# A change to a kernel

A Trainium2 kernel in Tile for eight cores. Each change is traced through the code before it is run; then its result is given, and at the end why.

## The inputs

From the reference program:

~~~python
kernel_name = 'mk_perceiver_d1_seqx_r2_0ef1a9'
~~~

The reference program's inputs, by name, type and shape, before any split over the cores:

~~~text
x: bfloat16 [1, 512, 512]
ctx_1024: bfloat16 [1, 8192, 512]
L0_xattn_Wq: bfloat16 [512, 512]
L0_xattn_bq: bfloat16 [512]
L0_xattn_Wk: bfloat16 [512, 512]
L0_xattn_bk: bfloat16 [512]
L0_xattn_Wv: bfloat16 [512, 512]
L0_xattn_bv: bfloat16 [512]
L0_xattn_We: bfloat16 [512, 512]
L0_xattn_be: bfloat16 [512]
L0_attn_W_qkva: bfloat16 [1536, 512]
L0_attn_gamma: bfloat16 [512]
L0_ffn_gate_w: bfloat16 [16, 512]
L0_ffn_w1: bfloat16 [16, 512, 512]
L0_ffn_w2: bfloat16 [16, 512, 512]
L0_ffn_shared_gu: bfloat16 [1024, 512]
L0_ffn_shared_down: bfloat16 [512, 512]
~~~

## The kernel

This version passes the check below.

~~~python
import concourse.bass as bass
import concourse.tile as tile
from concourse import mybir
BF = mybir.dt.bfloat16
F32 = mybir.dt.float32
I32 = mybir.dt.int32
ACT = mybir.ActivationFunctionType
ALU = mybir.AluOpType
AX = mybir.AxisListType
GROUPS = [list(range(8))]
SCALE = 1.0 / (32.0 ** 0.5)
LN_EPS = 1e-5
BIG = 1e26
MAGIC = float(0x5F3759DF)
TINY = LN_EPS * 1e-24 / 512.0
def input_shard_spec():
    every = ("core_a", "core_b", "hbm")
    return {
        "ctx_1024": (None, every, None),
        "L0_ffn_w1": (every, None, None),
        "L0_ffn_w2": (every, None, None),
    }
def kernel(tc, ins, outs):
    nc = tc.nc
    out = outs[0]
    pid = nc.partition_id()
    with tc.sbuf_pool(name="sb", bufs=1) as sb, \
            tc.psum_pool(name="ps", bufs=1, reuse_waits="tile") as psp, \
            tc.sbuf_pool(name="pp", bufs=6) as pp, \
            tc.manual_schedule():
        kept = {}
        def T(shape, dt, name):
            key = (name, *shape)
            if key not in kept:
                kept[key] = sb.tile(shape, dt, name=name)
            return kept[key]
        names = [0]
        def bank(b, shape=(128, 512)):
            names[0] += 1
            return psp.tile(list(shape), F32, name=f"b{names[0]}", offset=b * 2048)
        ring = [7]
        turn = [0]
        def ps_tile():
            turn[0] += 1
            return bank(ring[turn[0] % len(ring)])
        x = ins["x"][0]
        ctx = ins["ctx_1024"][0]
        xt = [T([128, 2, 512], BF, f"xt{c}") for c in range(2)]
        ctxT = [T([128, 4, 512], BF, f"ctxT{h}") for h in range(2)]
        wq = T([128, 4, 512], BF, "wq")
        wk = T([128, 4, 512], BF, "wk")
        wv = T([128, 4, 512], BF, "wv")
        we = T([128, 4, 512], BF, "we")
        w1T = [T([128, 4, 512], BF, f"w1T{e}") for e in range(2)]
        w2T = [T([128, 4, 512], BF, f"w2T{e}") for e in range(2)]
        wqg = T([128, 4, 1536], BF, "wqkvaT")
        guT = T([128, 4, 1024], BF, "guT")
        dnT = T([128, 4, 512], BF, "dnT")
        gwT = T([128, 4, 16], BF, "gwT")
        def wslice(key, lo, hi):
            return ins[key][:, lo:hi].rearrange("(k p) e -> p k e", p=128)
        def xload(c):
            nc.sync.dma_start(out=xt[c][:], in_=x[c * 256:(c + 1) * 256, :].rearrange("(q p) d -> p q d", p=128))
        xload(0)
        xload(1)
        nc.scalar.dma_start(out=wk[:, :, 0:128], in_=wslice("L0_xattn_Wk", 0, 128))
        nc.sync.dma_start_transpose(out=ctxT[0][:], in_=ctx[0:512, :])
        nc.scalar.dma_start(out=wv[:, :, 0:128], in_=wslice("L0_xattn_Wv", 0, 128))
        nc.scalar.preload_act_table_set("natural_log_exp_and_others")
        nc.sync.dma_start(out=wq[:, :, 0:128], in_=wslice("L0_xattn_Wq", 0, 128))
        nc.sync.dma_start_transpose(out=ctxT[1][:], in_=ctx[512:1024, :])
        for w, key in ((wq, "L0_xattn_Wq"), (wk, "L0_xattn_Wk"), (wv, "L0_xattn_Wv")):
            nc.sync.dma_start(out=w[:, :, 128:512], in_=wslice(key, 128, 512))
        nc.sync.dma_start(out=we[:], in_=wslice("L0_xattn_We", 0, 512))
        nc.sync.dma_start_transpose(out=wqg[:], in_=ins["L0_attn_W_qkva"][:, :])
        nc.sync.dma_start_transpose(out=gwT[:], in_=ins["L0_ffn_gate_w"][:, :])
        nc.sync.dma_start_transpose(out=guT[:], in_=ins["L0_ffn_shared_gu"][:, :])
        for e in range(2):
            nc.sync.dma_start_transpose(out=w1T[e][:], in_=ins["L0_ffn_w1"][e])
        nc.sync.dma_start_transpose(out=dnT[:], in_=ins["L0_ffn_shared_down"][:, :])
        for e in range(2):
            nc.sync.dma_start_transpose(out=w2T[e][:], in_=ins["L0_ffn_w2"][e])
        identb = T([128, 128], BF, "identb")
        nc.gpsimd.memset(identb[:], 1.0)
        nc.gpsimd.affine_select(out=identb[:], in_=identb[:], pattern=[[-1, 128]], compare_op=ALU.is_equal,
                                fill=0.0, base=0, channel_multiplier=1)
        braw = T([16, 128], BF, "braw")
        for i, key in enumerate(("L0_xattn_bq", "L0_xattn_be", "L0_attn_gamma", "L0_xattn_bv")):
            nc.gpsimd.dma_start(out=braw[4 * i:4 * i + 4, :], in_=ins[key][:].rearrange("(k p) -> k p", p=128))
        bcol = T([128, 16], F32, "bcol")
        bq, be, gam = (bcol[:, 4 * i:4 * i + 4] for i in range(3))
        bvh = T([128, 4], BF, "bvh")
        be2 = T([128, 4], F32, "be2")
        ones = T([128, 128], BF, "ones")
        nc.vector.memset(ones[:], 1.0 / 512.0)
        kT = T([128, 4, 1024], BF, "kT")
        qT = T([128, 4, 2, 256], BF, "qT")
        vaug = T([128, 8, 16, 33], BF, "vaug")
        nc.vector.memset(vaug[:, :, :, 32:33], 1.0)
        carry = [T([128, 4, 17], F32, f"carry{c}") for c in range(2)]
        nc.vector.memset(carry[0][:], 0.0)
        sel2 = T([128, 2, 32], BF, "sel2")
        nc.gpsimd.memset(sel2[:], 0.0)
        sel = sel2[:, 0, 0:16]
        own = T([128, 16], BF, "own")
        nc.gpsimd.tensor_copy(own[:], identb[:, bass.ds(pid * 16, 16)])
        def make_sel():
            self32 = T([128, 16], F32, "self32")
            nc.vector.tensor_reduce(out=self32[:], in_=identb[:].rearrange("p (r a) -> p a r", a=16), axis=AX.X, op=ALU.add)
            nc.vector.tensor_copy(sel, self32[:])
            nc.vector.tensor_copy(sel2[:, 1, 16:32], self32[:])
        epsb = T([128, 1], F32, "epsb")
        nc.vector.memset(epsb[:], LN_EPS)
        def warm(n, t):
            for i in range(n):
                nc.tensor.matmul(t[:, 0:128], lhsT=ones[:], rhs=ones[:], start=True, stop=True)
        def bc(ap, n=4):
            return ap.unsqueeze(1).to_broadcast([128, n, ap.shape[-1]])
        def rsqrt(out_, v, n, tag, eng=nc.vector):
            t = T([128, n], F32, "nr" + tag)
            eng.tensor_scalar(out=out_.bitcast(I32), in0=v.bitcast(I32), scalar1=-0.5, scalar2=MAGIC,
                              op0=ALU.mult, op1=ALU.add)
            for _ in range(2):
                eng.tensor_tensor(out=t[:], in0=out_, in1=out_, op=ALU.mult)
                if eng is nc.vector:
                    eng.scalar_tensor_tensor(out=t[:], in0=t[:], scalar=-0.5, in1=v, op0=ALU.mult, op1=ALU.mult)
                    eng.scalar_tensor_tensor(out=out_, in0=t[:], scalar=1.5, in1=out_, op0=ALU.add, op1=ALU.mult)
                else:
                    eng.tensor_tensor(out=t[:], in0=t[:], in1=v, op=ALU.mult)
                    eng.tensor_scalar(out=t[:], in0=t[:], scalar1=-0.5, scalar2=1.5, op0=ALU.mult, op1=ALU.add)
                    eng.tensor_tensor(out=out_, in0=out_, in1=t[:], op=ALU.mult)
        def biases(t):
            nc.tensor.matmul(t[:, 0:16], lhsT=braw[:], rhs=identb[0:16, 0:16], start=True, stop=True)
            nc.vector.tensor_copy(bcol[:], t[:, 0:16])
            nc.vector.tensor_copy(bvh[:], bcol[:, 12:16])
        xn0 = [T([128, 2, 512], BF, f"xn0_{c}") for c in range(2)]
        xc = [T([128, 4, 256], BF, f"xc{c}") for c in range(2)]
        mv = [T([128, 2, 2], F32, f"mv{c}") for c in range(2)]
        rstd = [T([128, 2], F32, f"rstd{c}") for c in range(2)]
        def x_stats(c, q):
            st = T([128, 2, 6], F32, f"bn{c}")
            nc.vector.bn_stats(out=st[:, q, :], in_=xt[c][:, q, :])
            nc.vector.bn_aggr(out=mv[c][:, q, :], in_=st[:, q, :])
        def x_rstd(c):
            nc.scalar.activation(rstd[c][:], mv[c][:, :, 1], ACT.Ln, bias=epsb[:])
            nc.scalar.activation(rstd[c][:], rstd[c][:], ACT.Exp, scale=-0.5)
        def x_norm(c):
            for q in range(2):
                nc.vector.tensor_scalar(out=xn0[c][:, q, :], in0=xt[c][:, q, :], scalar1=mv[c][:, q, 0:1],
                                        scalar2=rstd[c][:, q:q + 1], op0=ALU.subtract, op1=ALU.mult)
        def x_turn(c, half, t, eng="dve"):
            for i in range(2):
                m = 2 * half + i
                for q in range(2):
                    nc.tensor.matmul(t[:, i * 256 + q * 128:i * 256 + (q + 1) * 128], lhsT=xn0[c][:, q, m * 128:(m + 1) * 128],
                                     rhs=identb[:], start=(i == 0 and q == 0), stop=(i == 1 and q == 1))
            dst = xc[c][:, 2 * half:2 * half + 2, :].rearrange("p m t -> p (m t)")
            if eng == "act":
                nc.scalar.activation(dst, t, ACT.Identity)
            else:
                nc.vector.tensor_copy(dst, t)
        def q_proj(pairs, t):
            for i, (c, g) in enumerate(pairs):
                for k in range(4):
                    nc.tensor.matmul(t[:, i * 256:(i + 1) * 256], lhsT=wq[:, k, g * 128:(g + 1) * 128], rhs=xc[c][:, k, :],
                                     start=(i == 0 and k == 0), stop=(i == len(pairs) - 1 and k == 3))
            for i, (c, g) in enumerate(pairs):
                nc.vector.tensor_scalar(out=qT[:, g, c, :], in0=t[:, i * 256:(i + 1) * 256], scalar1=bq[:, g:g + 1], scalar2=None,
                                        op0=ALU.add)
        def k_proj(g, h, t, eng="dve"):
            for k in range(4):
                nc.tensor.matmul(t, lhsT=wk[:, k, g * 128:(g + 1) * 128], rhs=ctxT[h][:, k, :], start=(k == 0), stop=(k == 3))
            dst = kT[:, g, h * 512:(h + 1) * 512]
            if eng == "act":
                nc.scalar.activation(dst, t, ACT.Identity)
            else:
                nc.vector.tensor_copy(dst, t)
        def v_proj(g, h, t):
            for i in range(4):
                for k in range(4):
                    nc.tensor.matmul(t[:, i * 128:(i + 1) * 128], lhsT=ctxT[h][:, k, i * 128:(i + 1) * 128],
                                     rhs=wv[:, k, g * 128:(g + 1) * 128], start=(i == 0 and k == 0), stop=(i == 3 and k == 3))
            nc.vector.tensor_copy(vaug[:, 4 * h:4 * h + 4, 4 * g:4 * g + 4, 0:32],
                                  t.rearrange("p (i h e) -> p i h e", i=4, h=4))
        r1 = [[T([128, 2, 2, 128], BF, f"r1_{c}_{g}") for g in range(4)] for c in range(2)]
        r2 = [T([128, 8, 16], F32, f"r2_{c}") for c in range(2)]
        r3 = [T([128, 8, 4, 32], BF, f"r3_{c}") for c in range(2)]
        rw = [T([128, 2, 16], F32, f"rw_{c}") for c in range(2)]
        r4 = [[T([128, 512], BF, f"r4_{c}_{q}") for q in range(2)] for c in range(2)]
        r5 = [[T([128, 512], BF, f"r5_{c}_{q}") for q in range(2)] for c in range(2)]
        every = [t for c in range(2) for t in (*r1[c], r2[c], r3[c], rw[c], *r4[c], *r5[c])]
        def scores(i, c, g, ktp, safe=False):
            ts = [bank(2 * ((2 * i + pr) % 3), (128, 2, 2, 256)) for pr in range(2)]
            for kt in range(2):
                for pr in range(2):
                    for hh in range(2):
                        j = 2 * pr + hh
                        ko = (2 * ktp + kt) * 128
                        nc.tensor.matmul(ts[pr][:, hh, kt, :], lhsT=kT[32 * j:32 * j + 32, g, ko:ko + 128],
                                         rhs=qT[32 * j:32 * j + 32, g, c, :], start=not safe or kt == 0, stop=not safe)
            if safe:
                for j in range(4):
                    for kt in range(2):
                        nc.tensor.matmul(ts[j // 2][:, j % 2, kt, :], lhsT=pick[32 * j:32 * j + 32, 4 * g + j, :],
                                         rhs=mT[c][32 * j:32 * j + 32, :],
                                         start=False, stop=kt == 1)
            ps = []
            for pr in range(2):
                p = pp.tile([128, 2, 2, 256], BF, name="P")
                nc.scalar.activation(p[:], ts[pr][:], ACT.Exp, scale=SCALE)
                ps.append(p)
            return ps
        def av(g, ktp, pr, p, acc):
            for kt in range(2):
                for hh in range(2):
                    j = 2 * pr + hh
                    for qc in range(2):
                        first = ktp == 0 and pr == 0 and kt == 0 and hh == 0 and qc == 0
                        last = ktp == 3 and pr == 1 and kt == 1 and hh == 1 and qc == 1
                        nc.tensor.matmul(acc[:, qc, j, :], lhsT=p[:, hh, kt, qc * 128:(qc + 1) * 128],
                                         rhs=vaug[:, 2 * ktp + kt, 4 * g + j, :], start=first, stop=last)
        def finish_group(c, g, acc, cc, sems):
            ob = T([128, 2, 2, 128], BF, f"ob{c}_{g}")
            dst = ob[:, :, 1, :].rearrange("p q (h e) -> p q h e", e=32)
            if g == 3:
                sb4 = T([128, 2, 4, 1], F32, f"sb4_{c}_{g}")
                nc.vector.tensor_copy(sb4[:], acc[:, :, :, 32:33])
            nc.vector.tensor_copy(ob[:, :, 0, :].rearrange("p q (h e) -> p q h e", e=32), acc[:, :, :, 0:32])
            if g == 3 and c == 1:
                nc.scalar.activation(dst, sb4[:].to_broadcast([128, 2, 4, 32]), ACT.Identity)
            elif g == 3:
                nc.vector.tensor_copy(dst, sb4[:].to_broadcast([128, 2, 4, 32]))
            else:
                sb4 = T([128, 2, 4, 1], BF, f"sb4_{c}_{g}")
                nc.vector.tensor_copy(sb4[:], acc[:, :, :, 32:33])
                nc.gpsimd.tensor_copy(dst, sb4[:].to_broadcast([128, 2, 4, 32]))
            inc = cc.remote_dma_broadcast_einops(
                r1[c][g][:].rearrange("p q v e -> p (q v e)"), ob[:].rearrange("p q v e -> p (q v e)"),
                remote_sem=sems[max(g - 2, 0)], rearrange="R (S a) f -> S (R a) f")
            if g == 3:
                cc.wait_inc(sems[1], inc, acquire=[r1[c][3][:]])
            elif g == 2:
                cc.wait_inc(sems[0], 3 * inc, acquire=[r1[c][i][:] for i in range(3)])
        an = [T([128, 4, 32], BF, f"an{c}") for c in range(2)]
        u = [T([128, 4, 32], F32, f"u{c}") for c in range(2)]
        X = [{}, {}]
        def merge(c, gs):
            n = len(gs)
            po = ps_tile()
            for i, g in enumerate(gs):
                r = r1[c][g]
                for v in range(2):
                    for q in range(2):
                        o = (v * n + i) * 32 + 16 * q
                        nc.tensor.matmul(po[:, o:o + 16], lhsT=r[:, q, v, :], rhs=sel,
                                         start=(i == 0 and q == 0 and v == 0), stop=(i == n - 1 and q == 1 and v == 1))
            w = n * 32
            rs = T([128, w], F32, f"rS{c}_{gs[0]}")
            sl = slice(gs[0], gs[-1] + 1)
            nc.vector.reciprocal(rs[:], po[:, w:2 * w])
            nc.vector.tensor_tensor(out=an[c][:, sl, :].rearrange("p g t -> p (g t)"), in0=po[:, 0:w], in1=rs[:], op=ALU.mult)
            nc.vector.tensor_tensor(out=u[c][:, sl, :].rearrange("p g t -> p (g t)"), in0=po[:, w:2 * w], in1=rs[:], op=ALU.max)
        xb = [T([128, 4, 2, 16], F32, f"xb{c}") for c in range(2)]
        xbc = [T([128, 4, 32], F32, f"xbc{c}") for c in range(2)]
        xbh = T([128, 4, 2, 32], BF, "xbh")
        wem = T([128, 4, 128], BF, "wem")
        def own_x(t):
            for m in range(4):
                for k in range(4):
                    nc.tensor.matmul(t[:, 256 + m:257 + m], lhsT=we[:, k, m * 128:(m + 1) * 128], rhs=bvh[:, k:k + 1],
                                     start=(m == 0 and k == 0), stop=False)
            for c in range(2):
                for m in range(4):
                    for q in range(2):
                        o = ((c * 4 + m) * 2 + q) * 16
                        nc.tensor.matmul(t[:, o:o + 16], lhsT=xt[c][:, q, m * 128:(m + 1) * 128], rhs=own[:],
                                         start=False, stop=(o == 240))
            nc.vector.tensor_tensor(out=be2[:], in0=t[:, 256:260], in1=be, op=ALU.add)
            for c in range(2):
                nc.vector.tensor_tensor(out=xb[c][:].rearrange("p m q a -> p m (q a)"),
                                        in0=t[:, c * 128:(c + 1) * 128].rearrange("p (m s) -> p m s", m=4),
                                        in1=be2[:].unsqueeze(2).to_broadcast([128, 4, 32]), op=ALU.add)
                nc.vector.tensor_copy(xbh[:, :, c, :], xb[c][:].rearrange("p m q a -> p m (q a)"))
        def centre_x(t):
            for m in range(4):
                nc.tensor.matmul(t[:, 0:64], lhsT=ones[:], rhs=xbh[:, m].rearrange("p c t -> p (c t)"), start=(m == 0), stop=(m == 3))
            for c in range(2):
                nc.vector.tensor_tensor(out=xbc[c][:], in0=xb[c][:].rearrange("p m q a -> p m (q a)"),
                                        in1=bc(t[:, c * 32:(c + 1) * 32]), op=ALU.subtract)
        def we_mean(g):
            s = T([128, 1], F32, f"wes{g}")
            nc.vector.tensor_reduce(out=s[:], in_=we[:, g, :], axis=AX.X, op=ALU.add)
            nc.vector.tensor_scalar(out=wem[:, g, :], in0=s[:].to_broadcast([128, 128]), scalar1=-1.0 / 512.0, scalar2=None,
                                    op0=ALU.mult)
        eps2 = {}
        for tag, val in (("a", TINY * 2.0 ** 42), ("f", LN_EPS)):
            eps2[tag] = T([128, 1], F32, "eps2" + tag)
            nc.vector.memset(eps2[tag][:], val)
        ln21 = T([128, 1], F32, "ln21")
        nc.vector.memset(ln21[:], 21.0 * 0.6931471805599453)
        def out_proj(c, gs, xp, first, last):
            for g in gs:
                for m in range(4):
                    wm = we[:, g, m * 128:(m + 1) * 128]
                    a = an[c][:, g, :]
                    nc.tensor.matmul(xp[:, m * 32:(m + 1) * 32], lhsT=wm, rhs=a, start=(first and g == gs[0] and m == 0), stop=False)
                    nc.tensor.matmul(xp[:, m * 32:(m + 1) * 32], lhsT=wem[:, g, :], rhs=a, start=False, stop=(last and m == 3 and g == gs[-1]))
        def out_plain(c, xq):
            for g in range(4):
                for m in range(4):
                    nc.tensor.matmul(xq[:, m * 32:(m + 1) * 32], lhsT=we[:, g, m * 128:(m + 1) * 128], rhs=an[c][:, g, :],
                                     start=(g == 0 and m == 0), stop=(g == 3 and m == 3))
        def v3(ap):
            return ap.rearrange("p (m t) -> p m t", m=4)
        def inv_std(c, tag, st):
            rs = T([128, 32], F32, f"rs{tag}{c}")
            if c == 0:
                v = T([128, 32], F32, f"v{tag}{c}")
                nc.vector.tensor_scalar(out=v[:], in0=st[:, 0:32], scalar1=0.0 if tag == "a" else LN_EPS, scalar2=TINY,
                                        op0=ALU.add, op1=ALU.max)
                rsqrt(rs[:], v[:], 32, f"{tag}{c}")
            else:
                up = 2.0 ** 42 if tag == "a" else 1.0
                nc.scalar.activation(rs[:], st[:, 0:32], ACT.Ln, scale=up, bias=eps2[tag][:])
                nc.scalar.activation(rs[:], rs[:], ACT.Exp, scale=-0.5, bias=ln21[:] if tag == "a" else 0.0)
            return rs
        def square_mean(c, tag, d):
            sq = T([128, 4, 32], BF, f"sq{tag}{c}")
            nc.vector.tensor_tensor(out=sq[:], in0=d[:], in1=d[:], op=ALU.mult)
            X[c]["sq" + tag] = sq
        def mean_mm(*srcs):
            st = ps_tile()
            for i in range(4 * len(srcs)):
                nc.tensor.matmul(st[:, 0:32], lhsT=ones[:], rhs=srcs[i // 4][:, i % 4], start=(i == 0), stop=(i == 4 * len(srcs) - 1))
            return st
        def s1_first(c, gs, t=None):
            X[c]["xp"] = ps_tile() if t is None else t
            out_proj(c, gs, X[c]["xp"], True, gs[-1] == 3)
        def s1_last(c):
            d = X[c]["d"] = T([128, 4, 32], F32, f"d{c}")
            nc.vector.tensor_tensor(out=d[:], in0=v3(X[c]["xp"][:, 0:128]), in1=xbc[c][:], op=ALU.add)
            square_mean(c, "a", d)
        def s2(c):
            d = X[c]["d"]
            st = mean_mm(X[c]["sqa"])
            rs = inv_std(c, "a", st)
            xn = X[c]["xn"] = T([128, 4, 32], BF, f"xn{c}")
            nc.vector.scalar_tensor_tensor(out=xn[:], in0=bc(rs[:]), scalar=TINY ** -0.5, in1=d[:], op0=ALU.min, op1=ALU.mult)
        def s2_x1(c):
            x1 = X[c]["x1"] = T([128, 4, 32], F32, f"x1_{c}")
            xq = ps_tile()
            out_plain(c, xq)
            nc.vector.tensor_tensor(out=x1[:], in0=v3(xq[:, 0:128]), in1=xb[c][:].rearrange("p m q a -> p m (q a)"), op=ALU.add)
        def s3(c, cc, sems):
            for _ in s3_parts(c, cc, sems):
                pass
        def s3_parts(c, cc, sems):
            xn = X[c]["xn"]
            if len(ring) > 2:
                ha, hv, hq = (ps_tile()[:, 0:128] for _ in range(3))
            else:
                hp = ps_tile()
                ha, hv, hq = (hp[:, i * 128:(i + 1) * 128] for i in range(3))
            for j, (h, e0) in enumerate(((ha, 8), (hv, 4), (hq, 0))):
                if j == 2 and c == 0:
                    yield
                for i in range(4):
                    for k in range(4):
                        lone = len(ring) > 2
                        nc.tensor.matmul(h[:, i * 32:(i + 1) * 32], lhsT=wqg[:, k, (e0 + i) * 128:(e0 + i + 1) * 128], rhs=xn[:, k, :],
                                         start=(i == 0 and k == 0 and (lone or j == 0)),
                                         stop=(i == 3 and k == 3 and (lone or j == 2)))
            tz = T([128, 4, 2, 16], F32, f"tz{c}")
            a, a0 = az[c], a0z[c]
            ypl = T([128, 2, 128], F32, f"ypl{c}")
            pl, yl = ypl[:, 0, :], ypl[:, 1, :]
            tv = tz[:].rearrange("p m q t -> p (m q) t")
            nc.scalar.activation(tz[:].rearrange("p m q t -> p (m q t)"), ha, ACT.Tanh, scale=0.5)
            nc.vector.tensor_scalar(out=a[:, :, 1:16], in0=tv[:, :, 1:16], scalar1=0.5, scalar2=0.5, op0=ALU.mult, op1=ALU.add)
            nc.vector.tensor_scalar(out=a0[:, :, 0:1], in0=tv[:, :, 0:1], scalar1=0.5, scalar2=0.5, op0=ALU.mult, op1=ALU.add)
            a2 = a[:].rearrange("p s t -> p (s t)")
            nc.vector.tensor_tensor_scan(out=yl, data0=a2, data1=hv,
                                         initial=0.0, op0=ALU.mult, op1=ALU.add)
            nc.vector.tensor_tensor_scan(out=pl, data0=a2, data1=a0[:].rearrange("p s t -> p (s t)"),
                                         initial=0.0, op0=ALU.mult, op1=ALU.add)
            cy = T([128, 16], F32, f"cy{c}")
            nc.vector.tensor_copy(cy[:], ypl[:].rearrange("p v (s t) -> p (v s) t", t=16)[:, :, 15])
            inc = cc.remote_dma_broadcast_einops(r2[c][:], cy[:], remote_sem=sems[2], repeat="R p f -> S p R f")
            cc.wait_inc(sems[2], inc, acquire=[r2[c][:]])
            X[c]["gate"] = pl, yl, hq
        def s3_tail(c):
            pl, yl, hq = X[c]["gate"]
            nc.vector.tensor_tensor(out=yl, in0=yl, in1=hq, op=ALU.mult)
            nc.vector.tensor_tensor(out=pl, in0=pl, in1=hq, op=ALU.mult)
            X[c]["pl"], X[c]["yl"] = pl, yl
        def s3_add(c):
            yl = X[c]["yl"]
            nc.vector.tensor_tensor(out=yl, in0=yl, in1=X[c]["x1"][:].rearrange("p m t -> p (m t)"), op=ALU.add)
            ylh = X[c]["ylh"] = T([128, 4, 32], BF, f"ylh{c}")
            nc.vector.tensor_copy(ylh[:], v3(yl))
            if c == 1:
                nc.vector.tensor_copy(yaz[1][:, :, 0], carry[0][:, :, 16])
        def s4(c):
            pa, ya = paz[c], yaz[c]
            rr = r2[c][:].rearrange("p r (v m q) -> p v m q r", v=2, m=4, q=2)
            nc.vector.tensor_copy(pa[:, :, 1:17].rearrange("p m (q r) -> p m q r", q=2), rr[:, 0])
            nc.vector.tensor_copy(ya[:, :, 1:17].rearrange("p m (q r) -> p m q r", q=2), rr[:, 1])
            nc.vector.tensor_tensor_scan(out=carry[c][:].rearrange("p m s -> p (m s)"),
                                         data0=pa[:].rearrange("p m s -> p (m s)"),
                                         data1=ya[:].rearrange("p m s -> p (m s)"),
                                         initial=0.0, op0=ALU.mult, op1=ALU.add)
            x2 = X[c]["x2"] = T([128, 4, 32], F32, f"x2_{c}")
            mine = carry[c][:, :, 0:16].rearrange("p m (q r) -> p m q r", q=2)[:, :, :, bass.ds(pid, 1)]
            x2h = X[c]["x2h"] = T([128, 4, 32], BF, f"x2h{c}")
            for dst in (x2h, x2):
                nc.vector.tensor_tensor(out=dst[:].rearrange("p m (q t) -> p m q t", q=2),
                                        in0=X[c]["pl"].rearrange("p (m q t) -> p m q t", m=4, q=2),
                                        in1=mine.to_broadcast([128, 4, 2, 16]), op=ALU.mult)
            nc.vector.tensor_tensor(out=x2[:], in0=x2[:], in1=v3(X[c]["yl"]), op=ALU.add)
        def s5(c, between=lambda: None):
            x2 = X[c]["x2"]
            mt = mean_mm(X[c]["ylh"], X[c]["x2h"])
            between()
            d3 = X[c]["d3"] = T([128, 4, 32], F32, f"d{c}")
            nc.vector.tensor_tensor(out=d3[:], in0=x2[:], in1=bc(mt[:, 0:32]), op=ALU.subtract)
            square_mean(c, "f", d3)
        def s6(c, cc, sems, between=lambda: None):
            d3 = X[c]["d3"]
            st = mean_mm(X[c]["sqf"])
            between()
            rs = inv_std(c, "f", st)
            xf = X[c]["xf"] = T([128, 4, 32], F32, f"xf{c}")
            xh = X[c]["xh"] = T([128, 4, 32], BF, f"xh{c}")
            nc.vector.tensor_tensor(out=xh[:], in0=d3[:], in1=bc(rs[:]), op=ALU.mult)
            inc = cc.remote_dma_broadcast_einops(r3[c][:].rearrange("p r m t -> p r (m t)"), xh[:].rearrange("p m t -> p (m t)"),
                                                 remote_sem=sems[3], repeat="R p f -> S p R f")
            cc.wait_inc(sems[3], inc, acquire=[r3[c][:]])
            nc.vector.tensor_tensor(out=xf[:], in0=d3[:], in1=bc(rs[:]), op=ALU.mult)
        def s7_router(c, t=None):
            xf = X[c]["xf"]
            lg = ps_tile() if t is None else t
            for k in range(4):
                nc.tensor.matmul(lg[0:32, 0:16], lhsT=xf[:, k, :], rhs=gwf[:, k, :], start=(k == 0), stop=(k == 3))
            t8 = T([32, 8], F32, f"t8{c}")
            lgs = T([32, 16], F32, f"lgs{c}")
            nc.vector.tensor_copy(lgs[:], lg[0:32, 0:16])
            nc.vector.max(out=t8[:], in_=lgs[:])
            nm = T([32, 1], F32, f"nm{c}")
            nc.vector.tensor_scalar(out=nm[:], in0=t8[:, 0:1], scalar1=-1.0, scalar2=None, op0=ALU.mult)
            ex = T([32, 16], F32, f"ex{c}")
            X[c]["router"] = lgs, t8, nm, ex
        def s7_exp(c):
            lgs, t8, nm, ex = X[c]["router"]
            nc.scalar.activation(ex[:], lgs[:], ACT.Exp, bias=nm[:])
        def s7_weights(c, cc, sems):
            lgs, t8, nm, ex = X[c]["router"]
            wt = T([32, 16], F32, f"wt{c}")
            ws = T([32, 1], F32, f"ws{c}")
            nc.vector.scalar_tensor_tensor(out=wt[:], in0=lgs[:], scalar=t8[:, 3:4], in1=ex[:], op0=ALU.is_ge, op1=ALU.mult)
            nc.vector.tensor_reduce(out=ws[:], in_=wt[:], axis=AX.X, op=ALU.add)
            nc.vector.reciprocal(ws[:], ws[:])
            nc.vector.tensor_scalar(out=wt[:], in0=wt[:], scalar1=ws[:, 0:1], scalar2=None, op0=ALU.mult)
            inc = cc.remote_dma_broadcast_einops(rw[c][:], wt[:], remote_sem=sems[4], repeat="R (q a) f -> S (R a) q f",
                                                 sizes={"a": 16})
            cc.wait_inc(sems[4], inc, acquire=[rw[c][:]])
        def s7_shared(c, t=None):
            xh = X[c]["xh"]
            gp = ps_tile() if t is None else t
            for i in range(8):
                for k in range(4):
                    nc.tensor.matmul(gp[:, i * 32:(i + 1) * 32], lhsT=guT[:, k, i * 128:(i + 1) * 128], rhs=xh[:, k, :],
                                     start=(i == 0 and k == 0), stop=(i == 7 and k == 3))
            X[c]["gp"] = gp
        def s7_sh(c):
            gp = X[c]["gp"]
            sg = T([128, 128], F32, f"sg{c}")
            sh = X[c]["sh"] = T([128, 4, 32], BF, f"sh{c}")
            nc.scalar.activation(sg[:], gp[:, 0:128], ACT.Silu)
            nc.vector.tensor_tensor(out=sh[:].rearrange("p m t -> p (m t)"), in0=sg[:], in1=gp[:, 128:256], op=ALU.mult)
        def s8(c, n, t=None, part=(0, 1)):
            e, i2 = divmod(n, 2)
            if n == 0:
                X[c]["hid"] = T([128, 2, 4, 256], BF, f"hid{c}")
            if part[0] == 0:
                X[c]["h", n] = ps_tile() if t is None else t
            h = X[c]["h", n]
            for i in part:
                for k in range(4):
                    io = (2 * i2 + i) * 128
                    nc.tensor.matmul(h[:, i * 256:(i + 1) * 256], lhsT=w1T[e][:, k, io:io + 128],
                                     rhs=r3[c][:, :, k, :].rearrange("p r (q a) -> p q r a", a=16),
                                     start=(i == 0 and k == 0), stop=(i == 1 and k == 3))
        def s8_hid(c, n):
            e, i2 = divmod(n, 2)
            nc.scalar.activation(X[c]["hid"][:, e, 2 * i2:2 * i2 + 2].rearrange("p i t -> p (i t)"), X[c]["h", n][:], ACT.Silu)
        def s9_w(c):
            wmy = X[c]["wmy"] = T([128, 2, 2], F32, f"wmy{c}")
            nc.vector.tensor_copy(wmy[:], rw[c][:, :, bass.ds(pid * 2, 2)])
        def s9(c, q, e, lo=0, hi=4):
            hid = X[c]["hid"]
            if lo == 0:
                X[c]["o", q, e] = ps_tile()
            o = X[c]["o", q, e]
            for i in range(lo, hi):
                nc.tensor.matmul(o[:], lhsT=hid[:, e, i, 128 * q:128 * q + 128], rhs=w2T[e][:, i, :],
                                 start=(i == 0), stop=(i == 3))
        def s9_halves(c, q, cc, sems):
            hid = X[c]["hid"]
            pt = T([128, 512], BF, f"pt{c}_{q}")
            for h in range(2):
                o = ps_tile()
                sl = slice(256 * h, 256 * h + 256)
                for i in range(4):
                    nc.tensor.matmul(o[:, 0:256], lhsT=hid[:, 1, i, 128 * q:128 * q + 128], rhs=w2T[1][:, i, sl],
                                     start=(i == 0), stop=(i == 3))
                nc.vector.scalar_tensor_tensor(out=pt[:, sl], in0=o[:, 0:256], scalar=X[c]["wmy"][:, q, 1:2],
                                               in1=X[c]["o0", q][:, sl], op0=ALU.mult, op1=ALU.add)
            s9_out(c, q, pt, cc, sems)
        def s9_scale(c, q):
            o0 = X[c]["o0", q] = pp.tile([128, 512], F32, name="s")
            nc.scalar.activation(o0[:], X[c]["o", q, 0][:], ACT.Identity, scale=X[c]["wmy"][:, q, 0:1])
        def s9_send(c, q, cc, sems):
            pt = T([128, 512], BF, f"pt{c}_{q}")
            nc.vector.scalar_tensor_tensor(out=pt[:], in0=X[c]["o", q, 1][:], scalar=X[c]["wmy"][:, q, 1:2],
                                           in1=X[c]["o0", q][:], op0=ALU.mult, op1=ALU.add)
            s9_out(c, q, pt, cc, sems)
        def s9_out(c, q, pt, cc, sems):
            inc = cc.remote_dma_broadcast_einops(r4[c][q][:], pt[:], remote_sem=sems[5 + q], rearrange="R (S a) f -> S (R a) f")
            cc.wait_inc(sems[5 + q], inc, acquire=[r4[c][q][:]])
        def s10(c):
            dp = ps_tile()
            for m in range(4):
                for i in range(4):
                    nc.tensor.matmul(dp[:, m * 32:(m + 1) * 32], lhsT=dnT[:, i, m * 128:(m + 1) * 128], rhs=X[c]["sh"][:, i, :],
                                     start=(m == 0 and i == 0), stop=(m == 3 and i == 3))
            X[c]["dp"] = dp
        def s10_add(c):
            dp, x3 = X[c]["dp"], X[c]["x2"]
            nc.vector.tensor_tensor(out=x3[:], in0=x3[:], in1=v3(dp[:, 0:128]), op=ALU.add)
            hi = X[c]["hi"] = T([128, 4, 32], BF, f"hi{c}")
            lo = X[c]["lo"] = T([128, 4, 32], BF, f"lo{c}")
            eng = nc.vector if c else nc.gpsimd
            eng.tensor_copy(hi[:], x3[:])
            eng.tensor_tensor(out=lo[:], in0=x3[:], in1=hi[:], op=ALU.subtract)
        def s10_res(c):
            t = ps_tile()
            for m in range(4):
                for part in ("hi", "lo"):
                    nc.tensor.matmul(t[0:32, m * 128:(m + 1) * 128], lhsT=X[c][part][:, m, :], rhs=identb[:],
                                     start=(m == 0 and part == "hi"), stop=(m == 3 and part == "lo"))
            res = X[c]["res"] = T([32, 512], F32, f"res{c}")
            nc.scalar.activation(res[:], t[0:32, :], ACT.Identity)
        def s11_ready(c, q, halves):
            X[c]["fp", q] = halves
            for h, t in enumerate(halves):
                for m in range(2):
                    for part in ("hi", "lo"):
                        nc.tensor.matmul(t[0:16, m * 128:(m + 1) * 128], lhsT=X[c][part][:, 2 * h + m, 16 * q:16 * q + 16],
                                         rhs=identb[:], start=(m == 0 and part == "hi"), stop=False)
        def s11_sum(c, q, cc, sems):
            fo = T([16, 512], BF, f"fs{c}_{q}")
            for h, t in enumerate(X[c]["fp", q]):
                sl = slice(256 * h, 256 * h + 256)
                nc.tensor.matmul(t[0:16, 0:256], lhsT=sel, rhs=r4[c][q][:, sl], start=False, stop=True)
                if h:
                    nc.vector.tensor_copy(fo[:, sl], t[0:16, 0:256])
                else:
                    nc.scalar.activation(fo[:, sl], t[0:16, 0:256], ACT.Identity)
            s11_out(c, q, fo[:], cc, sems)
        def s11(c, q, cc, sems):
            fp = ps_tile()
            fo = T([32, 512], BF, f"fo{c}_{q}")
            nc.tensor.matmul(fp[0:32, :], lhsT=sel2[:, q, :], rhs=r4[c][q][:], start=True, stop=True)
            nc.vector.tensor_tensor(out=fo[:], in0=fp[0:32, :], in1=X[c]["res"][:], op=ALU.add)
            s11_out(c, q, fo[16 * q:16 * q + 16, :], cc, sems)
        def s11_out(c, q, fo, cc, sems):
            inc = cc.remote_dma_broadcast_einops(r5[c][q][:], fo, remote_sem=sems[7 + q], repeat="R a f -> S (R a) f")
            cc.wait_inc(sems[7 + q], inc, acquire=[r5[c][q][:]])
            nc.sync.dma_start(out=out[0, c * 256 + q * 128:c * 256 + (q + 1) * 128, :], in_=r5[c][q][:])
        okb = [T([128, 128], BF, f"ok{c}") for c in range(2)]
        cnt = T([128, 1], F32, "cnt")
        rc = T([128, 8], F32, "rc")
        flag = T([128, 1], I32, "flag")
        def guard(c):
            nc.gpsimd.tensor_scalar(out=okb[c][:], in0=u[c][:].rearrange("p g t -> p (g t)"), scalar1=BIG, scalar2=None,
                                    op0=ALU.is_le)
        def guard_send(cc, sem):
            t = ps_tile()
            for c in range(2):
                nc.tensor.matmul(t[:, 0:128], lhsT=ones[:], rhs=okb[c][:], start=c == 0, stop=c == 1)
            junk = T([128, 128], F32, "junk")
            nc.scalar.activation(junk[:], t[:, 0:128], ACT.Identity, accum_out=cnt[:])
            inc = cc.remote_dma_broadcast_einops(rc[:].unsqueeze(2), cnt[:], remote_sem=sem, repeat="R p f -> S p R f")
            cc.wait_inc(sem, inc, acquire=[rc[:]])
        def guard_read():
            n = 8
            while n > 1:
                n //= 2
                nc.gpsimd.tensor_tensor(out=rc[:, 0:n], in0=rc[:, 0:n], in1=rc[:, n:2 * n], op=ALU.add)
            nc.gpsimd.tensor_scalar(out=flag[:], in0=rc[:, 0:1], scalar1=511.9, scalar2=None, op0=ALU.is_lt)
        def row_max(cc, sem):
            mx = T([128, 4, 16], F32, "mx")
            gm = T([128, 64], F32, "gm")
            m2 = T([128, 2], F32, "m2")
            hl = T([128, 4, 4, 2, 16], BF, "hl")
            for cq in range(4):
                c, qc = divmod(cq, 2)
                for hd in range(16):
                    g, j = divmod(hd, 4)
                    for h in range(2):
                        t = ps_tile()
                        nc.tensor.matmul(t[:], lhsT=qT[32 * j:32 * j + 32, g, c, qc * 128:(qc + 1) * 128],
                                         rhs=kT[32 * j:32 * j + 32, g, h * 512:(h + 1) * 512], start=True, stop=True)
                        nc.vector.tensor_reduce(out=m2[:, h:h + 1], in_=t[:], axis=AX.X, op=ALU.max)
                    nc.vector.tensor_tensor(out=mx[:, cq, hd:hd + 1], in0=m2[:, 0:1], in1=m2[:, 1:2], op=ALU.max)
            inc = cc.remote_dma_broadcast_einops(rm[:], mx[:].rearrange("p c h -> p (c h)"), remote_sem=sem,
                                                 repeat="R p f -> S p R f")
            cc.wait_inc(sem, inc, acquire=[rm[:]])
            nc.vector.tensor_reduce(out=gm[:], in_=rm[:].rearrange("p r f -> p f r"), axis=AX.X, op=ALU.max)
            g3 = gm[:].rearrange("p (c h) -> p c h", c=4)
            for j in range(4):
                nc.vector.tensor_copy(hl[:, :, j, 0, :], g3)
                nc.vector.tensor_tensor(out=hl[:, :, j, 1, :], in0=g3, in1=hl[:, :, j, 0, :], op=ALU.subtract)
            for cq in range(4):
                c, qc = divmod(cq, 2)
                t = ps_tile()
                nc.tensor.matmul(t[:, 0:128], lhsT=hl[:, cq].rearrange("p j v h -> p (j v h)"), rhs=identb[:], start=True, stop=True)
                nc.vector.tensor_copy(mT[c][:, qc * 128:(qc + 1) * 128], t[:, 0:128])
            nc.vector.tensor_scalar(out=pick, in0=sel.unsqueeze(2).to_broadcast([128, 16, 128]), scalar1=-1.0, scalar2=None,
                                    op0=ALU.mult)
        rm = T([128, 8, 64], F32, "rm")
        mT = [T([128, 256], BF, f"mT{c}") for c in range(2)]
        pick = wq[:].rearrange("p k (h e) -> p (k h) e", e=128)
        gwf = T([128, 4, 16], F32, "gwf")
        az, a0z, paz, yaz = ([T(sh, F32, f"{n}{c}") for c in range(2)] for n, sh in
                             (("az", [128, 8, 16]), ("a0z", [128, 8, 16]), ("paz", [128, 4, 17]), ("yaz", [128, 4, 17])))
        for t in (*az, *a0z, *paz, *yaz):
            nc.gpsimd.memset(t[:], 0.0)
        beside = dict(enumerate((
            (v_proj, 0, 0), (k_proj, 0, 1), (v_proj, 0, 1), (q_proj, [(1, 0), (0, 1)]),
            (k_proj, 1, 0), (v_proj, 1, 0), (k_proj, 1, 1), (v_proj, 1, 1), (q_proj, [(0, 2), (0, 3)]),
            (k_proj, 2, 0), (k_proj, 2, 1), (v_proj, 2, 0), (v_proj, 2, 1), (k_proj, 3, 0), (k_proj, 3, 1),
            (v_proj, 3, 0), (v_proj, 3, 1), (q_proj, [(1, 1), (1, 2)]), (q_proj, [(1, 3)]), (own_x,), (centre_x,))))
        order = [(0, 0), (1, 0), (0, 1), (0, 2), (0, 3), (1, 1), (1, 2), (1, 3)]
        steps = [(c, g, ktp) for c, g in order for ktp in range(4)]
        wt_ = bank(6)
        x_stats(0, 0)
        x_stats(0, 1)
        x_rstd(0)
        x_stats(1, 0)
        x_norm(0)
        x_stats(1, 1)
        warm(55, wt_)
        x_turn(0, 0, bank(0)[:])
        x_turn(0, 1, bank(1)[:], eng="act")
        x_rstd(1)
        biases(bank(2))
        k_proj(0, 0, bank(4)[:], eng="act")
        x_norm(1)
        q_proj([(0, 0)], bank(3))
        x_turn(1, 0, bank(5)[:])
        x_turn(1, 1, bank(4)[:])
        for k in range(4):
            nc.gpsimd.tensor_scalar(out=wqg[:, k, :], in0=wqg[:, k, :], scalar1=gam[:, k:k + 1], scalar2=None, op0=ALU.mult)
        nc.gpsimd.tensor_copy(gwf[:], gwT[:])
        with tc.collective(replica_groups=GROUPS, shared_outs=[t[:] for t in (rc, *every)], sems=19) as cc:
            sems = [cc.sems[0:9], cc.sems[9:18]]
            P = {}
            acc = {}
            def do_av(i, pr):
                c, g, ktp = steps[i]
                if (c, g) not in acc:
                    acc[c, g] = bank(6, (128, 2, 4, 33))
                av(g, ktp, pr, P[i][pr], acc[c, g])
                if ktp == 3 and pr == 1:
                    finish_group(c, g, acc[c, g], cc, sems[c])
            s0, s1 = sems
            gates = s3_parts(0, cc, s0)
            plan = [
                (43, lambda: merge(0, [0, 1, 2])),
                (45, lambda: merge(0, [3])),
                (46, lambda: (s1_first(0, [0, 1, 2, 3]), s1_last(0))),
                (48, lambda: s2(0)),
                (51.5, lambda: next(gates)),
                (53, lambda: next(gates, None)),
                (54, lambda: s3_tail(0)),
                (57, lambda: (s2_x1(0), s3_add(0), s4(0))),
                (59.5, lambda: s5(0)),
                (61, lambda: s6(0, cc, s0)),
                (62, lambda: warm(10, bank(7))),
                (63, lambda: merge(1, [0, 1])),
                (64, lambda: (merge(1, [2]), s7_router(0, bank(2)), s7_shared(0, bank(3)))),
            ]
            dve = {14: make_sel, 16: lambda: we_mean(0), 17: lambda: we_mean(1), 18: lambda: we_mean(2), 19: lambda: we_mean(3)}
            n = len(steps)
            ring[:] = [6]
            def place(h):
                while plan and plan[0][0] <= h:
                    plan.pop(0)[1]()
            for i in range(n + 1):
                if i < n:
                    c, g, ktp = steps[i]
                    P[i] = scores(i, c, g, ktp)
                    place(2 * i - 0.5)
                if i >= 1:
                    do_av(i - 1, 0)
                turned = i >= 1 and steps[i - 1][2] == 3
                if turned:
                    do_av(i - 1, 1)
                if i == 3:
                    nc.scalar.preload_act_table_set("exp_and_others")
                if i in beside:
                    fn, *args = beside[i]
                    fn(*args, ps_tile()[:])
                else:
                    place(2 * i)
                if i == 0:
                    ring[:] = [7]
                if i >= 1 and not turned:
                    do_av(i - 1, 1)
                place(2 * i + 1)
                if i in dve:
                    dve[i]()
            assert not plan
            LN, SILU = "natural_log_exp_and_others", "silu_and_others"
            ring[:] = [4, 5, 0, 1, 2, 3]
            turn[0] = -1
            s7_exp(0)
            nc.scalar.preload_act_table_set(LN)
            s1_first(1, [0, 1, 2], bank(6))
            merge(1, [3])
            guard(0)
            guard(1)
            s8(0, 0, part=(0,))
            out_proj(1, [3], X[1]["xp"], False, True)
            s1_last(1)
            s8(0, 0, part=(1,))
            s8(0, 1, bank(7), part=(0,))
            s2(1)
            nc.scalar.preload_act_table_set(SILU)
            s8(0, 1, part=(1,))
            s8(0, 2, part=(0,))
            s7_weights(0, cc, s0)
            ring[:] = [2, 4, 0]
            turn[0] = -1
            s3(1, cc, s1)
            ring[:] = [6, 2, 4, 5, 3, 0, 1, 7]
            turn[0] = -1
            s8_hid(0, 0)
            s8_hid(0, 1)
            s7_sh(0)
            s2_x1(1)
            s8(0, 2, part=(1,))
            s3_tail(1)
            s3_add(1)
            s8_hid(0, 2)
            s8(0, 3)
            s8_hid(0, 3)
            s10(0)
            nc.scalar.preload_act_table_set(LN)
            s9(0, 0, 0)
            s4(1)
            s9_w(0)
            s10_add(0)
            s9_scale(0, 0)
            s9(0, 0, 1, 0, 2)
            s5(1, lambda: (s9(0, 0, 1, 2, 4), s9(0, 1, 0, 0, 1)))
            guard_send(cc, cc.sems[18])
            s6(1, cc, s1, lambda: s9(0, 1, 0, 1, 4))
            s9_send(0, 0, cc, s0)
            s7_router(1)
            s7_shared(1)
            s7_exp(1)
            nc.scalar.preload_act_table_set(SILU)
            s7_weights(1, cc, s1)
            s9_scale(0, 1)
            s9(0, 1, 1)
            s9_send(0, 1, cc, s0)
            s7_sh(1)
            s10_res(0)
            s8(1, 0)
            s8_hid(1, 0)
            guard_read()
            s8(1, 1)
            s8_hid(1, 1)
            s8(1, 2)
            s8_hid(1, 2)
            s11(0, 0, cc, s0)
            s8(1, 3)
            s8_hid(1, 3)
            s9_w(1)
            s9(1, 0, 0)
            s9_scale(1, 0)
            s9(1, 1, 0)
            s9_scale(1, 1)
            s9(1, 0, 1)
            s9_send(1, 0, cc, s1)
            s9_halves(1, 1, cc, s1)
            s10(1)
            s10_add(1)
            s11(0, 1, cc, s0)
            s11_ready(1, 0, [ps_tile(), ps_tile()])
            s11_ready(1, 1, [ps_tile(), ps_tile()])
            s11_sum(1, 0, cc, s1)
            s11_sum(1, 1, cc, s1)
        redo = nc.values_load(flag[0:1, 0:1], min_val=0, max_val=1, skip_runtime_bounds_check_because="a comparison's result")
        with tc.If(redo > 0):
            with tc.collective(replica_groups=GROUPS, shared_outs=[t[:] for t in (rm, *every)], sems=19) as cc:
                sems = [cc.sems[0:9], cc.sems[9:18]]
                ring[:] = [7]
                row_max(cc, cc.sems[18])
                for c in range(2):
                    sm = sems[c]
                    X[c] = {}
                    for g in range(4):
                        ac = bank(6, (128, 2, 4, 33))
                        for ktp in range(4):
                            ps = scores(ktp, c, g, ktp, safe=True)
                            for pr in range(2):
                                av(g, ktp, pr, ps[pr], ac)
                        finish_group(c, g, ac, cc, sm)
                    ring[:] = [0, 1, 2, 3, 4, 5]
                    merge(c, [0, 1, 2, 3])
                    s1_first(c, [0, 1, 2, 3])
                    s1_last(c)
                    s2(c)
                    s2_x1(c)
                    s3(c, cc, sm)
                    s3_tail(c)
                    s3_add(c)
                    s4(c)
                    s5(c)
                    s6(c, cc, sm)
                    s7_shared(c)
                    s7_sh(c)
                    s7_router(c)
                    s7_exp(c)
                    s7_weights(c, cc, sm)
                    s9_w(c)
                    for n in range(4):
                        s8(c, n)
                        s8_hid(c, n)
                    for q in range(2):
                        for e in range(2):
                            s9(c, q, e)
                        s9_scale(c, q)
                        s9_send(c, q, cc, sm)
                    s10(c)
                    s10_add(c)
                    s10_res(c)
                    for q in range(2):
                        s11(c, q, cc, sm)
                    ring[:] = [7]
~~~

## The check

Each version is built for the chip and then run in the instruction-level simulator with its race detector on. The run must end, and the outputs must be finite and agree with the reference within bounds. A version can fail by a data race, a semaphore race, a deadlock, NaN or inf, wrong values, a read of memory that it has not written, or a refusal by the build. The simulator fills memory that was never written with NaN and refuses most reads of bytes that still belong to an earlier tile. Tile gives a tile its slot at its first write; tiles of one tag take their slots in the order in which the code first writes them, while other ready work may be reordered; a deadlock over slots is found when the kernel is built.

## Change 1, to the kernel above

~~~diff
--- before.py
+++ after.py
@@ -244,9 +244,9 @@
         an = [T([128, 4, 32], BF, f"an{c}") for c in range(2)]
         u = [T([128, 4, 32], F32, f"u{c}") for c in range(2)]
         X = [{}, {}]
-        def merge(c, gs):
+        def merge(c, gs, late=False, t=None):
             n = len(gs)
-            po = ps_tile()
+            po = ps_tile() if t is None else t
             for i, g in enumerate(gs):
                 r = r1[c][g]
                 for v in range(2):
@@ -259,7 +259,11 @@
             sl = slice(gs[0], gs[-1] + 1)
             nc.vector.reciprocal(rs[:], po[:, w:2 * w])
             nc.vector.tensor_tensor(out=an[c][:, sl, :].rearrange("p g t -> p (g t)"), in0=po[:, 0:w], in1=rs[:], op=ALU.mult)
-            nc.vector.tensor_tensor(out=u[c][:, sl, :].rearrange("p g t -> p (g t)"), in0=po[:, w:2 * w], in1=rs[:], op=ALU.max)
+            def merge_u():
+                nc.vector.tensor_tensor(out=u[c][:, sl, :].rearrange("p g t -> p (g t)"), in0=po[:, w:2 * w], in1=rs[:], op=ALU.max)
+            if late:
+                return merge_u
+            merge_u()
         xb = [T([128, 4, 2, 16], F32, f"xb{c}") for c in range(2)]
         xbc = [T([128, 4, 32], F32, f"xbc{c}") for c in range(2)]
         xbh = T([128, 4, 2, 32], BF, "xbh")
@@ -477,19 +481,19 @@
             sh = X[c]["sh"] = T([128, 4, 32], BF, f"sh{c}")
             nc.scalar.activation(sg[:], gp[:, 0:128], ACT.Silu)
             nc.vector.tensor_tensor(out=sh[:].rearrange("p m t -> p (m t)"), in0=sg[:], in1=gp[:, 128:256], op=ALU.mult)
-        def s8(c, n, t=None, part=(0, 1)):
+        def s8(c, n, t=None, lo=0, hi=8):
             e, i2 = divmod(n, 2)
-            if n == 0:
+            if n == 0 and lo == 0:
                 X[c]["hid"] = T([128, 2, 4, 256], BF, f"hid{c}")
-            if part[0] == 0:
+            if lo == 0:
                 X[c]["h", n] = ps_tile() if t is None else t
             h = X[c]["h", n]
-            for i in part:
-                for k in range(4):
-                    io = (2 * i2 + i) * 128
-                    nc.tensor.matmul(h[:, i * 256:(i + 1) * 256], lhsT=w1T[e][:, k, io:io + 128],
-                                     rhs=r3[c][:, :, k, :].rearrange("p r (q a) -> p q r a", a=16),
-                                     start=(i == 0 and k == 0), stop=(i == 1 and k == 3))
+            for ik in range(lo, hi):
+                i, k = divmod(ik, 4)
+                io = (2 * i2 + i) * 128
+                nc.tensor.matmul(h[:, i * 256:(i + 1) * 256], lhsT=w1T[e][:, k, io:io + 128],
+                                 rhs=r3[c][:, :, k, :].rearrange("p r (q a) -> p q r a", a=16),
+                                 start=(ik == 0), stop=(ik == 7))
         def s8_hid(c, n):
             e, i2 = divmod(n, 2)
             nc.scalar.activation(X[c]["hid"][:, e, 2 * i2:2 * i2 + 2].rearrange("p i t -> p (i t)"), X[c]["h", n][:], ACT.Silu)
@@ -687,9 +691,9 @@
                 (57, lambda: (s2_x1(0), s3_add(0), s4(0))),
                 (59.5, lambda: s5(0)),
                 (61, lambda: s6(0, cc, s0)),
-                (62, lambda: warm(10, bank(7))),
-                (63, lambda: merge(1, [0, 1])),
-                (64, lambda: (merge(1, [2]), s7_router(0, bank(2)), s7_shared(0, bank(3)))),
+                (61.5, lambda: X[1].update(mu=merge(1, [0, 1], late=True))),
+                (62, lambda: warm(10, bank(2))),
+                (64, lambda: (merge(1, [2], t=bank(1)), s7_router(0, bank(2)), s7_shared(0, bank(3)))),
             ]
             dve = {14: make_sel, 16: lambda: we_mean(0), 17: lambda: we_mean(1), 18: lambda: we_mean(2), 19: lambda: we_mean(3)}
             n = len(steps)
@@ -728,45 +732,44 @@
             s7_exp(0)
             nc.scalar.preload_act_table_set(LN)
             s1_first(1, [0, 1, 2], bank(6))
+            X[1]["mu"]()
+            s8(0, 0, hi=4)
             merge(1, [3])
             guard(0)
             guard(1)
-            s8(0, 0, part=(0,))
             out_proj(1, [3], X[1]["xp"], False, True)
             s1_last(1)
-            s8(0, 0, part=(1,))
-            s8(0, 1, bank(7), part=(0,))
+            s8(0, 0, lo=4)
+            s8(0, 1, bank(7), hi=2)
             s2(1)
             nc.scalar.preload_act_table_set(SILU)
-            s8(0, 1, part=(1,))
-            s8(0, 2, part=(0,))
+            s8(0, 1, lo=2)
+            s8(0, 2, hi=2)
             s7_weights(0, cc, s0)
-            ring[:] = [2, 4, 0]
+            ring[:] = [2, 5, 0]
             turn[0] = -1
             s3(1, cc, s1)
             ring[:] = [6, 2, 4, 5, 3, 0, 1, 7]
             turn[0] = -1
             s8_hid(0, 0)
             s8_hid(0, 1)
-            s7_sh(0)
             s2_x1(1)
-            s8(0, 2, part=(1,))
+            s8(0, 2, lo=2)
             s3_tail(1)
             s3_add(1)
             s8_hid(0, 2)
             s8(0, 3)
             s8_hid(0, 3)
-            s10(0)
             nc.scalar.preload_act_table_set(LN)
             s9(0, 0, 0)
             s4(1)
+            s7_sh(0)
             s9_w(0)
-            s10_add(0)
             s9_scale(0, 0)
-            s9(0, 0, 1, 0, 2)
-            s5(1, lambda: (s9(0, 0, 1, 2, 4), s9(0, 1, 0, 0, 1)))
+            s5(1, lambda: s9(0, 0, 1, 0, 3))
+            s10(0)
+            s6(1, cc, s1, lambda: (s9(0, 0, 1, 3, 4), s10_add(0), s9(0, 1, 0), s10_res(0)))
             guard_send(cc, cc.sems[18])
-            s6(1, cc, s1, lambda: s9(0, 1, 0, 1, 4))
             s9_send(0, 0, cc, s0)
             s7_router(1)
             s7_shared(1)
@@ -777,7 +780,6 @@
             s9(0, 1, 1)
             s9_send(0, 1, cc, s0)
             s7_sh(1)
-            s10_res(0)
             s8(1, 0)
             s8_hid(1, 0)
             guard_read()
~~~

### Trace

1. The hunks in order.
   - `merge` gains `late` and `t`. The last DVE op, `u[c] = max(po[w:2w], rs)`, becomes a closure, returned when `late`.
   - `s8` takes `lo, hi` over eight (i, k) pairs instead of `part`. `hid` is created when `n == 0 and lo == 0`.
   - Plan: `merge(1, [0, 1], late=True)` moves to 61.5 (ring bank 7). `warm` goes to bank 2. `merge(1, [2])` goes to bank 1.
   - Tail: `mu` runs after `s1_first(1, ...)`. `s8(0, 0, hi=4)` precedes `merge(1, [3])`. The s3 ring is [2, 5, 0]. `s7_sh(0)`, `s10(0)`, `s10_add(0)`, `s10_res(0)`, the `s9` pieces and `guard_send` move.

2. Loop trips that place the plan. Trip i=31 issues scores for step 31, then `place(61.5)` runs the late merge, `do_av(30, 0)` follows, and `place(62)` runs the warm. At i=32, both halves of `do_av(31)` run because step 31 has ktp 3, and then `place(64)` runs. Nothing stays in the plan, so `assert not plan` holds.

3. Are the bytes for the earlier merge there? It reads `r1[1][0]` and `r1[1][1]`. Group (1, 2) is steps 24 to 27, so `finish_group` runs at i=28 and issues `cc.wait_inc(sems[0], 3 * inc, acquire=[r1[c][i][:] for i in range(3)])`. That precedes i=31, so all three groups are acquired by one full count. `make_sel` ran at i=14.

4. Is bank 7 overwritten while `mu` still has to read it? Its users before are s5(0) at 59.5 and s6(0) at 61, whose `st` is read by DVE inside s6. After 61.5, warm takes bank 2, merge(1, [2]) bank 1, the router bank 2 and the shared projection bank 3. `beside` ends at index 20, so no `ps_tile()` falls in between. `s1_first` has bank 6. `X[1]["mu"]()` comes next, and `s8(0, 1, bank(7), hi=2)` is issued only later. The new bank-7 tile therefore follows the last read of the old one. Here `rs` is `rS1_0` of width 64, which no other call in the main path writes.

5. Banks 1 and 2 against scores. A scores tile is 2·2·256·4 = 4096 bytes, two banks.
   - Step 30: 60 % 3 = 0 gives banks 0–1, and 61 % 3 = 1 gives banks 2–3.
   - Step 31: 62 % 3 = 2 gives banks 4–5, and 63 % 3 = 0 gives banks 0–1.
   - Warm in bank 2 at 62 follows the Exp that read step 30's second tile.
   - Merge in bank 1 follows the Exp of step 31, issued inside `scores`. The tile reuse wait covers each.
   - The router's fresh bank-2 tile follows the warm on the same engine.

6. Does `s8` keep its accumulation flags? For ik = 0, i=0 and k=0, start is true. For ik = 4, i=1 and k=0, start is false on columns 256–511. The PSUM page of the Trainium skill says a first matmul clears the bits of the whole bank, so ik=4 overwrites. At ik=7, stop is true. Splits 0–3/4–7 and 0–1/2–7 cover each index once. Every intervening group must then lie in another bank, which the next step follows.

7. Tail ring [4, 5, 0, 1, 2, 3]: s8(0, 0) gets bank 4, merge(1, [3]) bank 5, s2's mean bank 0 and s8(0, 2) bank 1. Bank 1's merge tile was read at once by its DVE ops. `xp` stays in bank 6. The s3 ring [2, 5, 0] then gives ha bank 2 (router logits already copied), hv bank 5 (merge(1, [3]) read) and hq bank 0 (`st` read by Ln). Bank 4 still holds h(0, 0) until `s8_hid(0, 0)`, and the ring now avoids it. Bank 3 still holds `gp`.

8. Final ring [6, 2, 4, 5, 3, 0, 1, 7]. Turn by turn: s2_x1 6; s8(0, 3) 2; s9(0, 0, 0) 4; s5 mean 5; s9(0, 0, 1) 3; s10(0) 0; s6 mean 1; s9(0, 1, 0) 7; s10_res 6; guard_send 2; router 4; shared 5; s9(0, 1, 1) 3; s8(1, 0..2) 0, 1, 7; s11(0, 0) 6; s8(1, 3) 2.
   - Is `gp` in bank 3 lost? `s7_sh(0)` is issued after s4(1), before s5's `between` opens turn 4, so both its reads come first.
   - Bank 4: `s9_scale(0, 0)` reads before the router. Bank 7: `s9_scale(0, 1)` reads before s8(1, 2). Bank 3: `s9_send(0, 0)` reads before s9(0, 1, 1). Bank 0: `s10_add(0)` reads `dp` before s8(1, 0).
   - The rest: s9(1, 0, 0) 4; s9(1, 1, 0) 5; s9(1, 0, 1) 3; halves 0 and 1; s10(1) 7; s11(0, 1) 6; ready tiles 2, 4, 5, 3. Each earlier tile's last reader is already issued.

9. Data for the moved blocks. `s10(0)` reads `sh`, written by `s7_sh(0)` before it. `s10_add(0)` changes `x2` of c=0 after s5(0) and s6(0) read it, and `s10_res(0)` follows it with `hi` and `lo`. Its `res` is first used in s11(0, 0). `s9(0, 0, 1, 0, 3)` and `(3, 4)` cover i = 0–3 in bank 3, started and stopped once, and `s9_send` reads after.

10. `s7_sh(0)` uses Silu after `preload_act_table_set(LN)`. Would it read the wrong table? The Trainium skill's ScalarE page says a compiler back-end pass loads the table before each activation that needs one. The redo branch also alternates Silu and Exp without preloads. So the cost is time: more table loads.

11. Can the new order block? `s8(0, 0, hi=4)` makes PE wait for `r3[0]` before merge(1, [3]). Each peer sends it in s6(0) at 61, which needs nothing of merge(1, [3]). `guard_send` moves behind s6's send on every core alike, with its own `cc.sems[18]`. GpSimd runs both guards, then the hi and lo of c=0, then `guard_read`. PE's `s10_res` waits on the hi and lo of c=0, which need `dp`, the DVE add and what GpSimd was given before them, all of it issued before `s10_res`. No cycle closes. `mu` writes `u[1]` groups 0–1 before `guard(1)` reads.

12. Operands: `mu` has one PSUM input and one SBUF input, as before. GpSimd still touches only SBUF. No tile is added to SBUF. The riskiest new access is the deferred read of bank 7, closed by `X[1]["mu"]()` standing before `s8(0, 1, bank(7), hi=2)`. Next is `gp` in bank 3, closed by `s7_sh(0)` before turn 4. No fault was found, so the forecast is a pass.

Verdict before the run: it passes the check (chance of passing: 90 in 100).

### Result

The version passed the check.

## Why change 1 passed

A near version deadlocked:

~~~text
concourse.bass_interp.DeadlockException: Deadlock detected!
Tile b112_1904 (needed by I-1905, InstMatmult from kernel.py::255) is waiting for a slot of tag 'offset=14336 bytes=2048 bufs=1 align_bytes=32' of pool 'ps' (bufs=1); all of that tag's slots are held by b110_1842.
If the tiles on a line above must be live at the same time, raise bufs= for their tag or give some of them another tag.
If tiles on the same bytes must be live at the same time, give one of them other bytes, for example with offset= or a larger ring window.
Core 0, ins I-1906, InstMatmult from kernel.py::255 deadlocked waiting for instruction I-1905, InstMatmult from kernel.py::255 to start in instruction I-1906
[cut]
~~~

From that version to this one:

~~~diff
--- before.py
+++ after.py
@@ -245,7 +245,7 @@
         u = [T([128, 4, 32], F32, f"u{c}") for c in range(2)]
         X = [{}, {}]
-        def merge(c, gs, late=False):
+        def merge(c, gs, late=False, t=None):
             n = len(gs)
-            po = ps_tile()
+            po = ps_tile() if t is None else t
             for i, g in enumerate(gs):
                 r = r1[c][g]
@@ -694,5 +694,5 @@
                 (61.5, lambda: X[1].update(mu=merge(1, [0, 1], late=True))),
                 (62, lambda: warm(10, bank(2))),
-                (64, lambda: (merge(1, [2]), s7_router(0, bank(2)), s7_shared(0, bank(3)))),
+                (64, lambda: (merge(1, [2], t=bank(1)), s7_router(0, bank(2)), s7_shared(0, bank(3)))),
             ]
             dve = {14: make_sel, 16: lambda: we_mean(0), 17: lambda: we_mean(1), 18: lambda: we_mean(2), 19: lambda: we_mean(3)}
~~~

The easiest place to break was the bank-7 tile that the late merge leaves open. `merge(1, [0, 1], late=True)` at 61.5 takes `ps_tile()` with `ring[:] = [7]`, and its last reader, the `max` in `merge_u`, is issued only at `X[1]["mu"]()`, after the plan is empty. Any tile for bank 7 first written between those two points needs a slot still held.

In the near version `merge(1, [2])` at 64 had no `t=` and drew bank 7 from the ring as well. Its matmuls stood on PE before `s1_first(1, [0, 1, 2], bank(6))`, and `mu` stood on DVE behind merge(1, [2])'s own DVE ops, which need those matmuls. The message shows this: tag `offset=14336` is 7 × 2048, one buffer, held by b110_1842 and wanted by b112_1904 for an InstMatmult; `bank` numbers its tiles in call order, and 109 calls come before the late merge (8 ahead of the loop, 64 for scores, 8 for `acc`, 21 in `beside`, 8 in the plan), so b110 is the late merge's tile and b112 is merge(1, [2])'s. The warm's `bank(2)` between them accounts for b111.

`t=bank(1)` removes that request. The rule, from the message: a one-buffer tag gives no slot until its holder's last access. Afterwards bank 7 is next requested by `s8(0, 1, bank(7), hi=2)`, issued after `mu`. Bank 1 held step 31's second scores tile, whose Exp is issued inside `scores`.

On a chip. No chip run of this version is shown, and a pass in the simulator leaves that open.

The trace in hindsight. The forecast was right. Step 4 decided it: it followed bank 7 from 61.5 to `X[1]["mu"]()`, listed "merge(1, [2]) bank 1" among the tiles in between, and placed `s8(0, 1, bank(7), hi=2)` after the last read. It posed the danger as an overwrite; the near run shows that it is a cycle over the slot, found by the build, and the same line closes both. Step 5 gave bank 1's earlier reader. Recounted, the step-30 and step-31 scores banks, the eight `s8` indices and the final ring's turns agree. One detail is false, without effect on the forecast: step 9 says that s6(0) reads `x2`, but `s6` reads `d3`, which s5(0) made from `x2`, and not `x2` itself. Step 10 leaned on a skill page for the table load that the compiler back end inserts; nothing printed shows whether the simulator models the tables, so the pass does not settle that.

To carry over. When a PSUM tile's last read is deferred into a closure, list every tile of that bank requested between its matmuls and the closure's call: with one buffer per bank, any such request whose matmuls precede the call can close a cycle.
